# A change to a kernel

A Trainium2 kernel in raw Bass. Each change is traced through the code before it is run; then its result is given, and at the end why.

## The inputs

From the reference program:

~~~python
kernel_name = 'mk_decoder_postln_d1_seqx_r2_2adac8'
~~~

The reference program's inputs, by name, type and shape:

~~~text
x: float32 [16, 224, 512]
ctx_1024: float32 [16, 750, 512]
L0_attn_ln_gamma: float32 [512]
L0_attn_ln_beta: float32 [512]
L0_attn_w_qkv: float32 [512, 3072]
L0_attn_w_out: float32 [1024, 512]
L0_attn_log_temp: float32 [1]
L0_xattn_Wq: float32 [512, 512]
L0_xattn_bq: float32 [512]
L0_xattn_Wk: float32 [512, 512]
L0_xattn_bk: float32 [512]
L0_xattn_Wv: float32 [512, 512]
L0_xattn_bv: float32 [512]
L0_xattn_We: float32 [512, 512]
L0_xattn_be: float32 [512]
L0_ffn_ln1_weight: float32 [512]
L0_ffn_ln1_bias: float32 [512]
L0_ffn_ln2_weight: float32 [512]
L0_ffn_ln2_bias: float32 [512]
L0_ffn_qkv_weight: float32 [768, 512]
L0_ffn_proj_weight: float32 [512, 512]
L0_ffn_router_weight: float32 [512, 8]
L0_ffn_moe_w1: float32 [8, 512, 1024]
L0_ffn_moe_w2: float32 [8, 1024, 512]
~~~

## The kernel

This version passes the check below. Parts that the changes do not touch are left out, as marked.

~~~python
import math
from contextlib import ExitStack, contextmanager
import concourse.bass as bass
from concourse import mybir
F32 = mybir.dt.float32
BF16 = mybir.dt.bfloat16
I32 = mybir.dt.int32
U32 = mybir.dt.uint32
I16 = mybir.dt.int16
U8 = mybir.dt.uint8
ALU = mybir.AluOpType
ACT = mybir.ActivationFunctionType
# ... lines 13 to 17 left out
P = 128
NB, NS, D = 16, 224, 512
# ... lines 20 to 24 left out
HALF = NS // 2
NCTX, MT = 750, 6
MC = NCTX // MT
H2, DH2 = 16, 32
# ... lines 29 to 57 left out
class Chain:
    def __init__(self, eng, sem, base=0):
        self.eng, self.sem, self.base, self.n = eng, sem, base, 0
    def link(self, ins):
        ins.then_inc(self.sem, 1)
        self.n += 1
        self.eng.wait_ge(self.sem, self.base + self.n)
# ... lines 65 to 72 left out
def decoder_kernel(nc, a, out):
    V, S, G, PE = nc.vector, nc.scalar, nc.gpsimd, nc.tensor
    ctx = ExitStack()
    phase = Phases(nc)
    with ctx:
        arenas = []
        def open_arena(name, size, st):
            arenas.append((st.enter_context(nc.sbuf_tensor(name, [P, size // 4], F32)), {"low": 0, "high": size}))
            st.callback(arenas.pop)
        def own(name, shape, dt=F32, st=ctx):
            return st.enter_context(nc.sbuf_tensor(name, shape, dt))
        def sb(name, shape, dt=F32, st=ctx, side="low"):
            arena, ends = arenas[-1]
            words = -(-math.prod(shape[1:]) * SIZE[dt] // 32) * 8
            was = ends[side]
            at = was if side == "low" else was - 4 * words
            ends[side] = at + 4 * words if side == "low" else at
            now = ends[side]
            assert ends["low"] <= ends["high"], (name, ends)
            def release():
                assert ends[side] == now, f"{name} is not the last buffer"
                ends[side] = was
            st.callback(release)
            used = math.prod(shape[1:]) * SIZE[dt] // 4
            flat = arena[0:shape[0], at // 4:at // 4 + used].bitcast(dt)
            if len(shape) == 2:
                return flat
            letters = "abcd"[:len(shape) - 1]
            sizes = dict(zip(letters, shape[1:]))
            return flat.rearrange(f"p ({' '.join(letters)}) -> p {' '.join(letters)}", **sizes)
        def ps(name, shape, dt=F32, st=ctx):
            return st.enter_context(nc.psum_tensor(name, shape, dt))
# ... lines 105 to 116 left out
        ones = own("ones", [P, P])
# ... lines 118 to 128 left out
        psum = ps("psum", [P, 8, D])
# ... lines 130 to 218 left out
        def normalised(prefix, rows, stat, then=None, measured=False):
# ... lines 220 to 246 left out
        def cols(*ns):
# ... lines 248 to 475 left out
        with ExitStack() as st:
# ... lines 477 to 493 left out
            with phase("qd", "mm", "lv", "mv", "dm", "mt", "cl") as (block, (mm_done, lv_ready, moved, d_mm, max_taken, cleared)):
                @block.tensor
                def _(pe):
# ... lines 497 to 505 left out
                    def dots_of(p, b):
# ... lines 507 to 511 left out
                        for half in range(2):
                            for j in range(2):
                                at = slice(DH1 * j, DH1 * (j + 1))
                                rows = slice(b * NS + half * HALF, b * NS + (half + 1) * HALF)
# ... lines 516 to 613 left out
        with ExitStack() as st:
# ... lines 615 to 620 left out
            with phase("dq", "g0", "g1", "us", "mm", "rr", "rl", "tp", "lv", "ex", "rs", "s0", "s1") as (block, (
# ... lines 622 to 645 left out
                def _(dve):
# ... lines 647 to 650 left out
                    def below_largest(b, u, pr):
# ... lines 652 to 654 left out
                        dve.wait_ge(exp_done, n + 1)
# ... lines 656 to 672 left out
                def _(pool):
                    for n in range(NB * NP):
# ... lines 675 to 680 left out
                        G.tensor_scalar(top_g[:, n % 2, :], rm16[:, n % 2, :], col("below")[0:HALF], 1.0, ALU.add, ALU.mult).then_inc(top_ready, 1)
                @block.scalar
                def _(act):
                    act.sem_inc(exp_done, 2 * NP)
                    with act.Fori(0, NB // 2) as pair:
                        i = pair * 2
                        for u in range(2):
                            for pr in range(NP):
                                n = (i + u) * NP + pr
                                act.wait_ge(lv_ready, n + 1 + DB)
                                act.wait_ge(exp_done, n + (2 * NP - 1))
# ... lines 692 to 696 left out
                                last.then_inc(exp_done, 1)
                            act.wait_ge(exp_done, (i + u) * NP + 3 * NP)
# ... lines 699 to 739 left out
        with ExitStack() as st:
# ... lines 741 to 751 left out
            with phase("av", "l0", "l1", "sm", "ex", "ab", "tr", "at", "pv", "kp") as (block, (
# ... lines 753 to 757 left out
                def _(sp):
                    with sp.Fori(0, NB // 2) as pair:
                        for u in range(2):
                            b = pair * 2 + u
                            sp.wait_ge(exp_done, b * NP + NP)
# ... lines 763 to 768 left out
                def _(act):
# ... lines 770 to 773 left out
                    def body(b, u, first):
                        act.wait_ge(loaded[u], load_count(b, u))
                        for pr in range(NP):
                            n = b * NP + pr
                            act.wait_ge(a_ready, n + 1)
                            S.activation(e[:, pr % 2, :, :], d8[:, u, 2 * pr:2 * pr + 2, :], ACT.Exp,
                                         scale=col("minus_s_d")[0:HALF]).then_inc(exp_done, 1)
# ... lines 781 to 783 left out
                    act.sem_inc(exp_done, 2 * NP)
# ... lines 785 to 788 left out
                def _(dve):
# ... lines 790 to 794 left out
                    def body(b, u, first):
# ... lines 796 to 798 left out
                        for pr in range(NP):
                            n = b * NP + pr
                            dve.wait_ge(exp_done, n + 1 + 2 * NP)
# ... lines 802 to 815 left out
                def _(pe):
                    def values(b, u, pr):
                        n = b * NP + pr
                        pe.wait_ge(aT_ready, n + 1)
                        pe.wait_ge(kept, n + 1)
                        for j in range(2):
                            h = 2 * pr + j
                            for mt in range(2):
                                last = PE.matmul(psum[DH1 * j:DH1 * j + DH1, 4 + pr % 4, 0:NS], vb[:, u, mt, h * DH1:(h + 1) * DH1],
                                                 aT[:, pr % 2, j, mt * NS:(mt + 1) * NS], start=(mt == 0), stop=(mt == 1))
                        last.then_inc(pv_done, 1)
# ... lines 827 to 854 left out
        with ExitStack() as st:
            lv = sb("out_levels", [P, IN1 // P, LG * P], I16, st)
            with phase("ow", "lv", "oq", "mm", "ym") as (block, (levelled, oq_ready, mm_done, max_taken)):
                @block.vector
                def _(dve):
# ... lines 860 to 863 left out
                    for c in range(NCH1):
                        rows = slice(c * LG * P, (c + 1) * LG * P)
                        if c >= 1:
                            dve.wait_ge(oq_ready, c)
                        V.tensor_scalar(lv[:, :, :], oT[:, :, rows], col("off_o"), col("c_o"), ALU.add, ALU.mult).then_inc(levelled, 1)
                        dve.wait_ge(levelled, c + 1)
                        V.tensor_copy(oq[:, :, rows], lv[:, :, :]).then_inc(oq_ready, 1)
# ... lines 871 to 962 left out
        L2 = ExitStack()
        SCALE2 = 1.0 / math.sqrt(DH2)
        GH = P // DH2
        NG2 = H2 // GH
        NK = NCTX + 2
        HC = NK // 2
        TP = MT // 2
# ... lines 970 to 975 left out
        kT_h, kT_l = (own("k_T_" + n, [P, NG2, NK], F32R, L2) for n in ("high", "rest"))
        open_arena("arena_2", 96 * 1024, L2)
        We = sb("We", [P, KC, D], F32, L2)
        bias = sb("bias_qk_by_partition", [P, 2, NG2], F32, L2)
        bvT = sb("bias_v_by_partition", [P, KC], F32, L2)
        be = sb("bias_e", [HALF, D], F32, L2)
        onesb = sb("ones_bf16", [P, MC + 3], BF16, L2)
        rmx = sb("score_row_max", [HALF, 2, 2, GH], F32, L2)
        mm2 = sb("score_row_max_of_both", [HALF, 2, GH], F32, L2)
        nmx = sb("minus_row_max_two_parts", [HALF, 2, GH, DH2], BF16, L2)
        mxT = sb("minus_row_max_T", [P, NS], BF16, L2)
# ... lines 987 to 993 stand in the diff
            return a["ctx_1024"][bass.ds(b, 1)].rearrange("a (t p) d -> p (a t) d", p=MC)
        def rows_of_x1(b):
            return x1_d[bass.ts(b, NS), :].rearrange("(t p) d -> p t d", p=HALF)
        with ExitStack() as st:
            W = {n: sb(f"W{n}", [P, KC, D], F32, st) for n in "qkv"}
            with phase("w2", "w", "h", "z", "be", "bf", "r") as (block, (w_in, high, zeroed, be_mm, be_read, rows_in)):
                @block.sync
                def _(sp):
                    for n in "qkv":
                        sp.dma_start(W[n][:, :, :], a["L0_xattn_W" + n].rearrange("(k p) n -> p k n", p=P)).then_inc(w_in, 16)
                    sp.dma_start(We[:, :, :], a["L0_xattn_We"].rearrange("(k p) n -> p k n", p=P)).then_inc(w_in, 16)
# ... lines 1005 to 1007 left out
                    sp.dma_start(be[:, :], a["L0_xattn_be"].partition_broadcast(HALF)).then_inc(w_in, 16)
                    sp.dma_start(ctx_r[:, :, :], rows_of_context(0)).then_inc(rows_in, 16)
                    sp.dma_start(x1_r[:, :, :], rows_of_x1(0)).then_inc(rows_in, 16)
                    for u in range(2):
                        sp.dma_start(y2[:, u, :, :], rows_of_x1(u)).then_inc(rows_in, 16)
# ... lines 1013 to 1025 left out
                def _(dve):
# ... lines 1027 to 1029 left out
                    V.tensor_tensor(be[:, :], psum[0:HALF, 0, :], be[:, :], ALU.add)
                    for i, n in enumerate("qkv"):
                        dve.wait_ge(high, i + 1)
                        V.tensor_tensor(Wl[n][:, :, :], W[n][:, :, :], Wh[n][:, :, :].bitcast(F32), ALU.subtract)
        prob = sb("exps_by_key", [MC, TP, GH, 2 * NS], F32, L2)
        ROUNDS, ADDS = 2, 4
        some_exps = sb("exps_added_over_tiles_0_to_3_and_4_to_5", [MC, ROUNDS, GH, NS], F32, L2)
        C, Q, K, VV, O, M = "ctx", "q", "k", "v", "out", "max"
# ... lines 1038 to 1056 stand in the diff
            if unit[0] == M or unit in OF_THIS_BATCH:
                return True
            return not first if unit[0] == O else not last
        def batch_of(unit, b_before, b, b_next):
            if unit[0] == M or unit in OF_THIS_BATCH:
# ... lines 1062 to 1078 stand in the diff
                s_mm, exp_done, paired, sum_mm, av_mm, attended, o_mm, o_read, dch, r2_out)):
            y_in = (y_in0, y_in1)
            def loop(eng, first, body, final):
                first()
                body(0, 0, True, False)
# ... lines 1084 to 1087 left out
            def y_count(b, u):
                return b * 8 + (16 if u == 0 else 8)
# ... lines 1090 to 1094 left out
            def ctx_places(k, ctx_to, x_to):
# ... lines 1096 to 1100 left out
                return [(x_to[:, :, (k - MT) * HALF:(k - MT + 1) * HALF], slice(0, HALF))]
# ... lines 1102 to 1104 left out
            def _(sp):
                def load_rows(b):
                    sp.wait_ge(c_mm, b * NC2)
                    fence(sp)
                    sp.dma_start(ctx_r[:, :, :], rows_of_context(b)).then_inc(ctx_in, 16)
                    sp.dma_start(x1_r[:, :, :], rows_of_x1(b)).then_inc(x_in, 16)
# ... lines 1111 to 1117 stand in the diff
                    store(before, 1 - u)
                    if more:
                        load_rows(b + 2)
                    sp.wait_ge(r2_out, b * 16)
                    fence(sp)
                    load_y(b + 1, 1 - u)
                for here in (ctx_in, x_in, *y_in):
# ... lines 1125 to 1132 left out
                for b in (NB - 2, NB - 1):
                    store(b, b % 2)
                sp.wait_ge(r2_out, 16 * NB)
            @block.gpsimd
            def _(pool):
# ... lines 1138 to 1151 stand in the diff
                                        pool.wait_ge(paired, n * ADDS + (ADDS + 1 + s))
                                        G.tensor_tensor(some_exps[:, 0, :, :], some_exps[:, 0, :, :], prob[:, 1, :, s * NS:(s + 1) * NS],
                                                        ALU.add).then_inc(paired, 1)
            @block.tensor
            def _(pe):
                def three(to, wh, wl, xh, xl):
                    for k in range(KC):
                        PE.matmul(to, wh(k), xh(k), start=(k == 0), stop=False)
                        PE.matmul(to, wh(k), xl(k), start=False, stop=False)
                        last = PE.matmul(to, wl(k), xh(k), start=False, stop=(k == KC - 1))
                    return last
                def unit(kind, i, at, b, u):
                    if kind == M:
                        pe.wait_ge(nmx_ready, b * NG2 + (i + 1))
                        for half in range(2):
                            last = PE.transpose(psum[:, at, :].bitcast(BF16)[:, half * HALF:(half + 1) * HALF],
                                                nmx[:, half, :, :].rearrange("p j d -> p (j d)"), identb[0:HALF, 0:HALF])
                        last.then_inc(t_mm, 1)
                    elif kind == C:
                        if i == 0:
                            pe.wait_ge(ctx_in, b * 16 + 16)
                        if i == MT:
                            pe.wait_ge(x_in, b * 16 + 16)
                        n = MC if i < MT else HALF
                        to = ctx_psum(i, at)
                        for c in range(KC):
                            rows = ctx_r[:, i, c * P:(c + 1) * P] if i < MT else x1_r[:, i - MT, c * P:(c + 1) * P]
                            last = PE.transpose(to[:, c, :], rows, ident[0:n, 0:n])
                        last.then_inc(c_mm, 1)
                    elif kind == Q:
                        pe.wait_ge(c_rest, b * NC2 + NC2)
                        cols = slice(i * P, (i + 1) * P)
                        three(psum[:, at, 0:NS], lambda k: Wh["q"][:, k, cols], lambda k: Wl["q"][:, k, cols],
                              lambda k: x1T_h[:, k, :], lambda k: x1T_l[:, k, :]).then_inc(q_mm, 1)
                    elif kind == K:
                        pe.wait_ge(c_rest, b * NC2 + (MT if i % 2 else -(-HC // MC)))
                        cols = slice(i // 2 * P, (i // 2 + 1) * P)
                        keys = slice((i % 2) * HC, (i % 2 + 1) * HC)
                        three(psum[:, at, 0:HC], lambda k: Wh["k"][:, k, cols], lambda k: Wl["k"][:, k, cols],
                              lambda k: ctxT_h[:, k, keys], lambda k: ctxT_l[:, k, keys]).then_inc(k_mm, 1)
                    elif kind == VV:
                        pe.wait_ge(c_rest, b * NC2 + (i // 2 + 1))
                        keys, cols = slice(i // 2 * MC, (i // 2 + 1) * MC), slice(i % 2 * DV2, (i % 2 + 1) * DV2)
                        three(psum[0:MC, at, 0:DV2], lambda k: ctxT_h[:, k, keys], lambda k: ctxT_l[:, k, keys],
# ... lines 1196 to 1203 stand in the diff
                        pe.wait_ge(t_moved, b * NG2 + (i + 1))
                    elif kind == C:
                        pe.wait_ge(c_rest, b * NC2 + (i + 1))
                    elif kind == Q:
                        pe.wait_ge(q_moved, b * NG2 + (i + 1))
                    elif kind == K:
                        pe.wait_ge(k_moved, b * (2 * NG2) + (i + 1))
# ... lines 1211 to 1217 stand in the diff
                        return
                    earlier, back = earlier_in_bank(what, first, last)
                    if earlier is not None and back:
# ... lines 1221 to 1227 stand in the diff
                        for j in range(GH):
                            rows = slice(DH2 * j, DH2 * (j + 1))
                            last = PE.matmul(psum[0:HALF, j, 0:HC], q_[rows, g, half * HALF:(half + 1) * HALF], k_[rows, g, c * HC:(c + 1) * HC],
                                             start=(n == 0), stop=(n == 2))
                    last.then_inc(r_mm, 1)
                def scores(g, t):
                    for s in range(2):
                        keys = slice((2 * t + s) * MC, (2 * t + s + 1) * MC)
                        for n, (k_, q_) in enumerate(((kT_h, qT_h), (kT_h, qT_l), (kT_l, qT_h))):
                            for j in range(GH):
                                rows = slice(DH2 * j, DH2 * (j + 1))
                                PE.matmul(psum[0:MC, j, s * NS:(s + 1) * NS], k_[rows, g, keys], q_[rows, g, :], start=(s == 0 and n == 0), stop=False)
                    for s in range(2):
                        for j in range(GH):
                            rows = slice(DH2 * j, DH2 * (j + 1))
                            last = PE.matmul(psum[0:MC, j, s * NS:(s + 1) * NS], onesb[rows, 0:MC], mxT[rows, :], start=False, stop=(s == 1))
                    last.then_inc(s_mm, 1)
                def values(u, g, t):
                    for s in range(2):
# ... lines 1247 to 1259 stand in the diff
                    b_next, b_before = b + 1, b - 1 if not first else None
                    for g in range(NG2):
                        n = b * NG2 + g
                        more = not (last and g == NG2 - 1)
                        g_r = (g + 1) % NG2
                        def slot(i):
                            for what in WINDOWS[g][i]:
                                dense(what, b, b_next, b_before, u, first, last)
                        def next_max(i):
                            if not more:
# ... lines 1270 to 1274 left out
                            else:
                                pe.wait_ge(exp_done, n * TP + i)
                            row_max(g_r, i)
                        def next_scores(t):
                            if more:
                                pe.wait_ge(r_free, n * 4 + (4 + t + 1))
                            elif t == 0:
                                pe.wait_ge(r_free, n * 4 + 4)
                            else:
                                pe.wait_ge(exp_done, n * TP + t)
# ... lines 1285 to 1315 stand in the diff
                    for i in range(4):
                        if i >= 1:
# ... lines 1318 to 1329 stand in the diff
                def unit(kind, i, at, b, u):
                    if kind == M:
                        act.wait_ge(t_mm, b * NG2 + (i + 1))
                        S.copy(mxT[:, :], psum[:, at, :].bitcast(BF16)[:, 0:NS]).then_inc(t_moved, 1)
                    elif kind == C:
                        act.wait_ge(c_mm, b * NC2 + (i + 1))
                        for place, part_of in ctx_places(i, ctxT_h, x1T_h):
                            done = S.copy(place, ctx_psum(i, at)[:, :, part_of])
                        done.then_inc(c_high, 1)
                    elif kind == Q:
                        act.wait_ge(q_mm, b * NG2 + (i + 1))
                        S.activation(qT_h[:, i, :], psum[:, at, 0:NS], ACT.Identity, bias=bias[:, 0, i:i + 1], scale=1.0).then_inc(q_high, 1)
                    elif kind == K:
                        act.wait_ge(k_mm, b * (2 * NG2) + (i + 1))
                        S.activation(k_place(kT_h, i), psum[:, at, 0:HC], ACT.Identity, bias=bias[:, 1, i // 2:i // 2 + 1], scale=1.0).then_inc(k_high, 1)
                    elif kind == VV:
                        act.wait_ge(v_mm, b * NV2 + (i + 1))
                        S.copy(vR[:, u, i // 2, i % 2 * DV2:(i % 2 + 1) * DV2], psum[0:MC, at, 0:DV2]).then_inc(v_moved, 1)
                def body(b, u, first, last):
                    for g in range(NG2):
                        n = b * NG2 + g
                        def slot(i):
                            for what in WINDOWS[g][i]:
                                if present(what, first, last):
                                    unit(*what, bank(what), batch_of(what, b - 1, b, b + 1), 1 - u)
                        unit(M, g, bank((M, g)), b, u)
                        slot(0)
                        for t in range(TP):
                            act.wait_ge(s_mm, n * TP + (t + 1))
                            act.wait_ge(av_mm, n * TP + (t + 1))
# ... lines 1360 to 1369 stand in the diff
                PER = 4
                def unit(kind, i, at, b, u):
                    if kind == C:
                        dve.wait_ge(c_high, b * NC2 + (i + 1))
                        for (place, part_of), (high, _) in zip(ctx_places(i, ctxT_l, x1T_l), ctx_places(i, ctxT_h, x1T_h)):
                            done = V.tensor_tensor(place, ctx_psum(i, at)[:, :, part_of], high.bitcast(F32), ALU.subtract)
                        done.then_inc(c_rest, 1)
                    elif kind == Q:
                        dve.wait_ge(q_high, b * NG2 + (i + 1))
                        V.scalar_tensor_tensor(qT_l[:, i, :], psum[:, at, 0:NS], bias[:, 0, i:i + 1], qT_h[:, i, :].bitcast(F32),
                                               ALU.add, ALU.subtract).then_inc(q_moved, 1)
                    elif kind == K:
                        dve.wait_ge(k_high, b * (2 * NG2) + (i + 1))
                        V.scalar_tensor_tensor(k_place(kT_l, i), psum[:, at, 0:HC], bias[:, 1, i // 2:i // 2 + 1], k_place(kT_h, i).bitcast(F32),
                                               ALU.add, ALU.subtract).then_inc(k_moved, 1)
# ... lines 1385 to 1392 stand in the diff
                def combine(m, ch):
                    dve.wait_ge(r_free, m * 4 + 4)
# ... lines 1395 to 1443 stand in the diff
        open_arena("arena_3", ARENA_3, L3)
        NJ = P // NB
        H3, KV, DH3 = 16, 4, 32
        SCALE3 = 1.0 / math.sqrt(DH3)
# ... lines 1448 to 1459 left out
        QR = P // KV
# ... lines 1461 to 1470 left out
        with ExitStack() as st:
# ... lines 1472 to 1508 left out
            with phase("a3", "w", "pr", "wb", "w2", "io", "pp", "wm", "wv", *[f"x{i}" for i in range(RING)], "ln", "xm", "xv", "qm", "qv", "km", "kv", "vm", "vv",
# ... lines 1510 to 1527 left out
                def bank(*u):
                    return psum[:, 4 + place[u] % 4, :]
# ... lines 1530 to 1548 left out
                def _(pool):
                    G.iota(ids[:, 0, :], [[0, P]], base=0, channel_multiplier=1)
                    G.iota(ids[:, 1, :], [[1, P]], base=0, channel_multiplier=0).then_inc(iota_done, 1)
# ... lines 1552 to 1555 left out
                    for g in range(NG3):
                        for t in range(LG):
                            pool.wait_ge(o_read, g * LG + (t + 1))
                            G.tensor_tensor(xr[:, g % RING, t, :], xr[:, g % RING, t, :], raw[:, t, :], ALU.add).then_inc(base_done, 1)
                @block.tensor
                def _(pe):
                    def emptied(kind, g, i):
                        if kind == "W":
                            pe.wait_ge(w_moved, i + 1)
                        elif kind == "X":
                            pe.wait_ge(xt_moved, g * LG + (i + 1))
                        elif kind == "Q":
                            pe.wait_ge(q_moved, g * QH + (i + 1))
                        elif kind == "K":
                            pe.wait_ge(k_moved, g + 1)
                        elif kind == "V":
                            pe.wait_ge(v_moved, g + 1)
                        elif kind == "R":
                            pe.wait_ge(r_moved, g * LG + (i + 1))
                        elif kind == "L":
                            pe.wait_ge(l_moved, g + 1)
                        else:
                            pe.wait_ge(o_read, g * LG + (i + 1))
# ... lines 1579 to 1581 left out
                    def weights(n):
                        bank_free("W", 0, n)
                        to = bank("W", 0, n)
# ... lines 1585 to 1618 left out
                    def scores(g):
# ... lines 1620 to 1623 left out
                        for t in range(LG):
                            for r in range(4):
                                for c in range(KV):
                                    rows = slice(t * P + r * QR, t * P + (r + 1) * QR)
# ... lines 1628 to 1630 left out
                    def values(g):
                        pe.wait_ge(et_ready, g + 1)
                        pe.wait_ge(v_moved, g + 1)
                        for t in range(LG):
                            for c in range(KV):
                                for r in range(4):
                                    keys = slice(r * QR, (r + 1) * QR)
                                    d = slice(c * DH3, (c + 1) * DH3)
                                    at = (c * LG + t) * P
                                    last = PE.matmul(psum[d, r, t * P:(t + 1) * P], v3[keys, g % 2, t, d], score[keys, at:at + P], start=True, stop=True)
                        last.then_inc(av_mm, 1)
# ... lines 1642 to 1655 left out
                    def out(g):
                        for t in range(LG):
# ... lines 1658 to 1661 left out
                            last.then_inc(o_mm, 1)
# ... lines 1663 to 1677 left out
                def _(act):
# ... lines 1679 to 1700 left out
                    def project(g):
                        for t in range(LG):
# ... lines 1703 to 1705 left out
                            S.copy(lnT[:, :, t * P:(t + 1) * P], bank("X", g, t).rearrange("p (k n) -> p k n", k=KC)).then_inc(xt_moved, 1)
                    def queries_keys_values(g):
                        for j in range(QH):
# ... lines 1709 to 1711 left out
                            S.copy(q3[:, j, :], bank("Q", g, j)).then_inc(q_moved, 1)
                        act.wait_ge(k_mm, g + 1)
                        S.copy(k3[:, :], bank("K", g, 0)).then_inc(k_moved, 1)
# ... lines 1715 to 1717 left out
                        S.copy(v3[:, g % 2, :, :], bank("V", g, 0).rearrange("p (t n) -> p t n", t=LG)).then_inc(v_moved, 1)
                    def exps(g):
                        act.wait_ge(s_ready, g + 1)
                        S.activation(expo, expo, ACT.Exp).then_inc(exp_done, 1)
                    def attended(g):
                        act.wait_ge(av_mm, g + 1)
                        if g >= 1:
                            act.wait_ge(o_mm, g * LG)
# ... lines 1726 to 1728 left out
                    def route(g):
                        for t in range(LG):
# ... lines 1731 to 1733 left out
                            S.copy(xT2[:, t, :, :], bank("R", g, t).rearrange("p (k n) -> p k n", k=KC)).then_inc(r_moved, 1)
                        act.wait_ge(l_mm, g + 1)
                        S.copy(logit[:, g * LG:(g + 1) * LG, :], bank("L", g, 0)[:, 0:LG * E].rearrange("p (t e) -> p t e", t=LG)).then_inc(l_moved, 1)
# ... lines 1737 to 1757 left out
                def _(dve):
# ... lines 1759 to 1798 left out
                    def normed(g):
# ... lines 1800 to 1810 left out
                        V.tensor_tensor(lnx[:, :, :], lnx[:, :, :], wb1[:, 1, :].unsqueeze(1).broadcast_to([P, LG, D]), ALU.add).then_inc(ln_ready, 1)
                    def shifted(g):
# ... lines 1813 to 1818 left out
                        rows = expo.rearrange("p (x k) -> p x k", k=QR)
                        ch.link(V.tensor_reduce(mx3[:, :], rows, axis=AX.X, op=ALU.max))
                        V.tensor_tensor(rows, rows, mx3[:, :].unsqueeze(2).broadcast_to([P, LG * H3, QR]), ALU.subtract).then_inc(s_ready, 1)
                    def probabilities(g):
                        dve.wait_ge(exp_done, g + 1)
                        rows = expo.rearrange("p (x k) -> p x k", k=QR)
# ... lines 1825 to 1828 left out
                    def residual(g):
                        for t in range(LG):
                            dve.wait_ge(o_mm, g * LG + (t + 1))
                            if g >= 1:
                                dve.wait_ge(base_done, (g - 1) * LG + (t + 1))
                            V.tensor_tensor(raw[:, t, :], bank("O", g, t), xr[:, g % RING, t, :], ALU.add).then_inc(o_read, 1)
# ... lines 1835 to 1893 left out
        with ExitStack() as st:
# ... lines 1895 to 1906 left out
            with phase("sl", "id", "tp", "df", "ex", "ch", "ready", "mm", "w") as (block, (
# ... lines 1908 to 1930 left out
                def _(dve):
# ... lines 1932 to 1944 left out
                    from_, to = sums_a, sums_b
                    for back in (1, 2, 4, 8, 16):
                        ch.link(V.tensor_tensor(to[:, FRONT:, :], from_[:, FRONT:, :], from_[:, FRONT - back:FRONT + TT - back, :], ALU.add))
                        from_, to = to, from_
# ... lines 1949 to 1989 left out
        with phase("mo", "w1", "w2", "h1", "h2", "r1", "r2", "g0", "g1", "tm", "th", "tr", "fm", "ge", "gh", "gr",
# ... lines 1991 to 2057 left out
            def _(pe):
# ... lines 2059 to 2074 left out
                def body(e, v, q, b, u, more):
# ... lines 2076 to 2078 left out
                    for f in range(NF):
# ... lines 2080 to 2083 left out
                        cols = slice(f * P, (f + 1) * P)
# ... lines 2085 to 2088 left out
                    for t in range(BT):
# ... lines 2090 to 2093 left out
                        rows = slice(t * P, t * P + n)
# ... lines 2095 to 2151 left out
            def _(dve):
# ... lines 2153 to 2161 left out
                def rest_x(q, b):
                    for t in range(BT):
                        dve.wait_ge(xT_high, BT * b + t + 1)
                        cols = x_cols(q, t)
# ... lines 2166 to 2279 left out
~~~

## The check

Each version is built for the chip and then run in the instruction-level simulator with its race detector on. The run must end, and the outputs must be finite and agree with the reference within bounds. A version can fail by a data race, a semaphore race, a deadlock, NaN or inf, wrong values, a read of memory that it has not written, or a refusal by the build. The simulator fills memory that was never written with NaN and refuses most reads of bytes that still belong to an earlier tile.

## Change 1, to the kernel above

~~~diff
--- before.py
+++ after.py
@@ -987,7 +987,7 @@
         x1_r = sb("x1_rows", [HALF, 2, D], F32, L2)
         y2 = sb("x1_rows_then_out_rows", [HALF, 2, 2, D], F32, L2)
         inv = sb("inverse_sums", [P, NS], F32, L2)
-        o2T = sb("out_T", [P, NG2, NS], F32, L2)
+        o2T = sb("out_T", [P, 2, NG2, NS], F32, L2)
         vR = sb("v_rows", [MC, 2, MT, D], F32, L2)
         ctx_r = sb("ctx_rows", [MC, MT, D], F32, L2)
         def rows_of_context(b):
@@ -1038,19 +1038,25 @@
         NC2 = MT + 2
         NV2 = 2 * MT
         DV2 = D // 2
+        NO2 = 4
         WINDOWS = (
-            (((Q, 3),), ((K, 6),), ((K, 7),), ((O, 0),), ((C, 0), (C, 1)), ((O, 1),), ((C, 2), (C, 3))),
-            (((C, 4), (C, 5)), ((K, 0),), ((C, 6), (C, 7)), ((K, 1),), ((VV, 0),), ((VV, 1), (VV, 2)), ((Q, 0),)),
-            (((Q, 1),), ((K, 2),), ((VV, 3),), ((K, 3),), ((VV, 4),), ((VV, 5),), ((VV, 6),)),
-            (((Q, 2),), ((K, 4),), ((VV, 7),), ((K, 5),), ((VV, 8),), ((VV, 9), (VV, 10)), ((VV, 11),)),
+            (((K, 6),), ((K, 7),), ((Q, 3), (C, 0)), ((O, 0),), ((VV, 0), (C, 1)), ((VV, 1), (C, 2))),
+            (((VV, 2), (C, 3)), ((O, 1),), ((VV, 3), (C, 4)), ((K, 0),), ((VV, 4), (C, 5)), ((VV, 5), (C, 6))),
+            (((VV, 6), (C, 7)), ((K, 1),), ((O, 2),), ((VV, 7), (Q, 0)), ((K, 2),), ((O, 3),)),
+            (((K, 3),), ((VV, 8), (Q, 1)), ((K, 4),), ((VV, 9), (Q, 2)), ((K, 5),), ((VV, 10), (VV, 11))),
         )
+        DENSE_BANKS = (4, 5, 7)
+        NDB = len(DENSE_BANKS)
+        VALUE_BANK = 6
         OF_THIS_BATCH = ((K, 6), (K, 7), (Q, 3))
         ORDER = []
         for g in range(NG2):
+            if g in (2, 3):
+                ORDER.append(None)
             ORDER.append((M, g))
             for slot in WINDOWS[g]:
                 ORDER.extend(slot)
-        assert len(ORDER) % 2 == 0
+        assert len(ORDER) % NDB == 0
         FIRST = [(C, i) for i in range(NC2)] + [(Q, 0), (K, 0), (K, 1), (Q, 1), (K, 2), (K, 3), (Q, 2), (K, 4), (K, 5)]
         FIRST += [(VV, i) for i in range(NV2)]
         def present(unit, first, last):
@@ -1062,17 +1068,23 @@
                 return b
             return b_before if unit[0] == O else b_next
         def bank(unit):
-            return 4 + ORDER.index(unit) % 2
+            return DENSE_BANKS[ORDER.index(unit) % NDB]
         def earlier_in_bank(unit, first, last):
-            at = ORDER.index(unit) - 2
-            while at >= 0 and not present(ORDER[at], first, last):
-                at -= 2
+            at = ORDER.index(unit) - NDB
+            while at >= 0 and (ORDER[at] is None or not present(ORDER[at], first, last)):
+                at -= NDB
             if at >= 0:
                 return ORDER[at], 0
             if first:
                 return None, 0
-            at = len(ORDER) + ORDER.index(unit) - 2 - 2 * (ORDER.index(unit) // 2)
+            at += len(ORDER)
+            assert ORDER[at] is not None and ORDER[at][0] != O
             return ORDER[at], 1
+        def last_in_bank(i):
+            at = len(ORDER) - NDB + i
+            while ORDER[at] is None or not present(ORDER[at], False, True):
+                at -= NDB
+            return ORDER[at]
         with phase("x2", "c", "x", "y0", "y1", "yb", "cmm", "chi", "clo", "qmm", "qhi", "qmv", "kmm", "khi", "kmv", "vmm", "vmv", "rmm", "rfr", "nmx", "tmm", "tmv",
                    "smm", "exp", "ps", "sum", "avm", "att", "omm", "ord", "dch", "st") as (block, (
                 ctx_in, x_in, y_in0, y_in1, y_ready, c_mm, c_high, c_rest, q_mm, q_high, q_moved, k_mm, k_high, k_moved, v_mm, v_moved, r_mm, r_free, nmx_ready, t_mm, t_moved,
@@ -1111,7 +1123,7 @@
                 def load_y(b, u):
                     sp.dma_start(y2[:, u, :, :], rows_of_x1(b)).then_inc(y_in[u], 16)
                 def store(b, u):
-                    sp.wait_ge(o_read, b * 2 + 2)
+                    sp.wait_ge(o_read, b * NO2 + NO2)
                     fence(sp)
                     sp.dma_start(r2_d[bass.ts(b, NS), :].rearrange("(t p) d -> p t d", p=HALF), y2[:, u, :, :]).then_inc(r2_out, 16)
                 def body(b, before, u, more):
@@ -1138,14 +1150,15 @@
                 with pool.Fori(0, NB // 2) as pair:
                     for u in range(2):
                         b = pair * 2 + u
-                        pool.wait_ge(y_in[u], y_count(b, u))
-                        G.tensor_tensor(y2[:, u, :, :], y2[:, u, :, :], be[:, :].unsqueeze(1).broadcast_to([HALF, 2, D]), ALU.add).then_inc(y_ready, 1)
                         for g in range(NG2):
                             n = b * NG2 + g
                             for t, r in ((0, 0), (TP - 1, 1)):
                                 pool.wait_ge(exp_done, n * TP + (t + 1))
                                 pool.wait_ge(sum_mm, n * ROUNDS + (r + 1))
                                 G.tensor_tensor(some_exps[:, r, :, :], prob[:, t, :, 0:NS], prob[:, t, :, NS:2 * NS], ALU.add).then_inc(paired, 1)
+                                if g == 0 and r == 0:
+                                    pool.wait_ge(y_in[u], y_count(b, u))
+                                    G.tensor_tensor(y2[:, u, :, :], y2[:, u, :, :], be[:, :].unsqueeze(1).broadcast_to([HALF, 2, D]), ALU.add).then_inc(y_ready, 1)
                                 if r == 0:
                                     pool.wait_ge(exp_done, n * TP + 2)
                                     for s in range(2):
@@ -1196,8 +1209,9 @@
                               lambda k: Wh["v"][:, k, cols], lambda k: Wl["v"][:, k, cols]).then_inc(v_mm, 1)
                     else:
                         pe.wait_ge(attended, b * NG2 + NG2 + 2)
+                        rows, cols = slice(i // 2 * HALF, (i // 2 + 1) * HALF), slice(i % 2 * DV2, (i % 2 + 1) * DV2)
                         for g in range(NG2):
-                            last = PE.matmul(psum[0:HALF, at, :], o2T[:, g, i * HALF:(i + 1) * HALF], We[:, g, :], start=(g == 0), stop=(g == NG2 - 1))
+                            last = PE.matmul(psum[0:HALF, at, 0:DV2], o2T[:, u, g, rows], We[:, g, cols], start=(g == 0), stop=(g == NG2 - 1))
                         last.then_inc(o_mm, 1)
                 def emptied(kind, i, b):
                     if kind == M:
@@ -1211,7 +1225,7 @@
                     elif kind == VV:
                         pe.wait_ge(v_moved, b * NV2 + (i + 1))
                     else:
-                        pe.wait_ge(o_read, b * 2 + (i + 1))
+                        pe.wait_ge(o_read, b * NO2 + (i + 1))
                 def dense(what, b, b_next, b_before, u, first, last):
                     kind, i = what
                     if not present(what, first, last):
@@ -1221,7 +1235,7 @@
                         emptied(*earlier, batch_of(earlier, None, b_before, b))
                     elif earlier is not None:
                         emptied(*earlier, batch_of(earlier, b_before, b, b_next))
-                    unit(kind, i, bank(what), batch_of(what, b_before, b, b_next), u)
+                    unit(kind, i, bank(what), batch_of(what, b_before, b, b_next), 1 - u)
                 def row_max(g, i):
                     half, c = i // 2, i % 2
                     for n, (q_, k_) in enumerate(((qT_h, kT_h), (qT_h, kT_l), (qT_l, kT_h))):
@@ -1247,13 +1261,13 @@
                         mt = 2 * t + s
                         for j in range(GH):
                             h = g * GH + j
-                            last = PE.matmul(psum[DH2 * j:DH2 * (j + 1), 6 + g % 2, 0:NS], vR[:, u, mt, h * DH2:(h + 1) * DH2],
+                            last = PE.matmul(psum[DH2 * j:DH2 * (j + 1), VALUE_BANK, 0:NS], vR[:, u, mt, h * DH2:(h + 1) * DH2],
                                              prob[:, t, j, s * NS:(s + 1) * NS], start=(mt == 0), stop=False)
                     last.then_inc(av_mm, 1)
                 def sums(n, g, r):
                     pe.wait_ge(paired, n * ADDS + (ADDS + 3 + r))
                     for j in range(GH):
-                        last = PE.matmul(psum[DH2 * j:DH2 * (j + 1), 6 + g % 2, NS:2 * NS], ones[0:MC, 0:DH2], some_exps[:, r, j, :],
+                        last = PE.matmul(psum[DH2 * j:DH2 * (j + 1), VALUE_BANK, NS:2 * NS], ones[0:MC, 0:DH2], some_exps[:, r, j, :],
                                          start=False, stop=(r == ROUNDS - 1))
                     last.then_inc(sum_mm, 1)
                 def body(b, u, first, last):
@@ -1285,31 +1299,30 @@
                             if t == 0:
                                 pe.wait_ge(t_moved, n + 1)
                             scores(g, t)
-                        def next_values(t):
-                            if t == 0:
-                                pe.wait_ge(attended, n + 1)
-                                if g == 0:
-                                    pe.wait_ge(v_moved, b * NV2 + NV2)
-                            pe.wait_ge(exp_done, n * TP + (t + 1))
-                            values(u, g, t)
-                            if t == TP - 1:
-                                sums(n, g, 0)
+                        def values_and_sums():
+                            pe.wait_ge(attended, n + 2)
+                            if g == 0:
+                                pe.wait_ge(v_moved, b * NV2 + NV2)
+                            for t in range(TP):
+                                pe.wait_ge(exp_done, n * TP + (t + 1))
+                                values(u, g, t)
+                            for r in range(ROUNDS):
+                                sums(n, g, r)
                         next_max(0)
                         dense((M, g), b, b_next, b_before, u, first, last)
                         slot(0)
-                        if not (first and g == 0):
-                            sums(n - 1, (g - 1) % NG2, 1)
                         for t in range(TP):
                             next_scores(t)
                             slot(2 * t + 1)
                             next_max(t + 1)
-                            slot(2 * t + 2)
-                            next_values(t)
+                            if t < TP - 1:
+                                slot(2 * t + 2)
+                        values_and_sums()
                 def first():
                     for i, (kind, j) in enumerate(FIRST):
-                        if i >= 2:
-                            emptied(*FIRST[i - 2], 0)
-                        unit(kind, j, 4 + i % 2, 0, 0)
+                        if i >= NDB:
+                            emptied(*FIRST[i - NDB], 0)
+                        unit(kind, j, DENSE_BANKS[i % NDB], 0, 0)
                     pe.wait_ge(v_moved, NV2)
                     pe.wait_ge(q_moved, NG2 - 1)
                     pe.wait_ge(k_moved, 2 * NG2 - 2)
@@ -1318,12 +1331,13 @@
                             pe.wait_ge(r_free, i)
                         row_max(0, i)
                 def final():
-                    sums(NB * NG2 - 1, NG2 - 1, 1)
-                    for i in range(2):
-                        if i == 0:
-                            pe.wait_ge(o_read, 2 * NB - 2)
-                            pe.wait_ge(t_moved, NB * NG2)
-                        unit(O, i, 4 + i, NB - 1, 1)
+                    for i in range(NO2):
+                        if i < NDB:
+                            earlier = last_in_bank(i)
+                            emptied(*earlier, batch_of(earlier, NB - 2, NB - 1, None))
+                        else:
+                            emptied(O, i - NDB, NB - 1)
+                        unit(O, i, DENSE_BANKS[i % NDB], NB - 1, 1)
                 loop(pe, first, body, final)
             @block.scalar
             def _(act):
@@ -1360,10 +1374,11 @@
                             act.wait_ge(paired, n * ADDS + (1, 3, 4)[t])
                             S.activation(prob[:, t, :, :], score_psum(MC, 2 * NS), ACT.Exp, scale=SCALE2).then_inc(exp_done, 1)
                             slot(2 * t + 1)
-                            slot(2 * t + 2)
+                            if t < TP - 1:
+                                slot(2 * t + 2)
                 def first():
                     for i, (kind, j) in enumerate(FIRST):
-                        unit(kind, j, 4 + i % 2, 0, 0)
+                        unit(kind, j, DENSE_BANKS[i % NDB], 0, 0)
                 loop(act, first, body, lambda: None)
             @block.vector
             def _(dve):
@@ -1385,8 +1400,9 @@
                     elif kind == O:
                         if i == 0:
                             dve.wait_ge(y_ready, b + 1)
-                        dve.wait_ge(o_mm, b * 2 + (i + 1))
-                        V.tensor_tensor(y2[:, u, i, :], psum[0:HALF, at, :], y2[:, u, i, :], ALU.add).then_inc(o_read, 1)
+                        dve.wait_ge(o_mm, b * NO2 + (i + 1))
+                        to = y2[:, u, i // 2, i % 2 * DV2:(i % 2 + 1) * DV2]
+                        V.tensor_tensor(to, psum[0:HALF, at, 0:DV2], to, ALU.add).then_inc(o_read, 1)
                 def reduce_max(m, i):
                     dve.wait_ge(r_mm, m * 4 + (i + 1))
                     return V.tensor_reduce(rmx[:, i // 2, i % 2, :], score_psum(HALF, HC), axis=AX.X, op=ALU.max).then_inc(r_free, 1)
@@ -1395,49 +1411,53 @@
                     ch.link(V.tensor_tensor(mm2[:, :, :], rmx[:, :, 0, :], rmx[:, :, 1, :], ALU.max))
                     ch.link(V.tensor_scalar(nmx[:, :, :, 0], mm2[:, :, :], -1.0, None, ALU.mult))
                     V.scalar_tensor_tensor(nmx[:, :, :, 1], mm2[:, :, :], -1.0, nmx[:, :, :, 0], ALU.mult, ALU.subtract).then_inc(nmx_ready, 1)
-                def attend(n, g, ch):
+                def attend(n, g, u, ch):
                     dve.wait_ge(sum_mm, n * ROUNDS + 2 * ROUNDS)
-                    ch.link(V.reciprocal(inv[:, :], psum[:, 6 + g % 2, NS:2 * NS]))
-                    V.tensor_tensor(o2T[:, g, :], psum[:, 6 + g % 2, 0:NS], inv[:, :], ALU.mult).then_inc(attended, 1)
+                    ch.link(V.reciprocal(inv[:, :], psum[:, VALUE_BANK, NS:2 * NS]))
+                    V.tensor_tensor(o2T[:, u, g, :], psum[:, VALUE_BANK, 0:NS], inv[:, :], ALU.mult).then_inc(attended, 1)
                 def body(b, u, first, last):
                     for g in range(NG2):
                         n = b * NG2 + g
                         more = not (last and g == NG2 - 1)
                         ch = Chain(dve, dch, n * 3 + 2) if not first or g else Chain(dve, dch, 2)
-                        def slot(i):
-                            for what in WINDOWS[g][i]:
+                        def empty(some):
+                            for what in some:
                                 if present(what, first, last):
                                     unit(*what, bank(what), batch_of(what, b - 1, b, b + 1), 1 - u)
                         if more:
                             reduce_max(n + 1, 0)
-                        slot(0)
                         if not (first and g == 0):
-                            attend(n - 1, (g - 1) % NG2, ch)
+                            attend(n - 1, (g - 1) % NG2, u if g else 1 - u, ch)
                         else:
                             dve.sem_inc(dch, 1)
+                        empty(WINDOWS[g][0])
                         ch.n, ch.base = 0, n * 3 + 3
                         for t in range(TP):
-                            slot(2 * t + 1)
+                            of_output = [what for what in WINDOWS[g][2 * t + 1] if what[0] == O]
+                            others = [what for what in WINDOWS[g][2 * t + 1] if what[0] != O]
+                            empty(of_output)
                             if more:
                                 reduce_max(n + 1, t + 1)
-                            slot(2 * t + 2)
-                        if more:
-                            combine(n + 1, ch)
+                                if t == TP - 1:
+                                    combine(n + 1, ch)
+                            empty(others)
+                            if t < TP - 1:
+                                empty(WINDOWS[g][2 * t + 2])
                 def first():
                     dve.sem_inc(av_mm, TP)
                     dve.sem_inc(sum_mm, ROUNDS)
                     dve.sem_inc(paired, ADDS)
                     dve.sem_inc(attended, 2)
                     for i, (kind, j) in enumerate(FIRST):
-                        unit(kind, j, 4 + i % 2, 0, 0)
+                        unit(kind, j, DENSE_BANKS[i % NDB], 0, 0)
                     for i in range(4):
                         reduce_max(0, i)
                     combine(0, Chain(dve, dch))
                 def final():
                     dve.wait_ge(attended, NB * NG2 + 1)
-                    attend(NB * NG2 - 1, NG2 - 1, Chain(dve, dch, (NB * NG2 - 1) * 3 + 3))
-                    for i in range(2):
-                        unit(O, i, 4 + i, NB - 1, 1)
+                    attend(NB * NG2 - 1, NG2 - 1, 1, Chain(dve, dch, (NB * NG2 - 1) * 3 + 3))
+                    for i in range(NO2):
+                        unit(O, i, DENSE_BANKS[i % NDB], NB - 1, 1)
                 loop(dve, first, body, final)
         L2.close()
         L3 = ExitStack()
~~~

### Trace

**Step 1. Hunks in order.**
- `o2T` becomes `[P, 2, NG2, NS]`.
- `NO2 = 4`, new `WINDOWS` (six slots per group), `DENSE_BANKS = (4, 5, 7)`, `VALUE_BANK = 6`, two `None` entries in `ORDER`.
- `bank`, `earlier_in_bank` and new `last_in_bank` step by 3.
- SP `store` waits `o_read` at `b * NO2 + NO2`.
- Pool moves its `y2 += be` into group 0, after the first add.
- PE: `O` becomes four 256-column units reading `o2T[:, u, ...]`; `dense` passes `1 - u`; values and sums of all tiles run together at the group's end in bank 6; `first` and `final` use three banks.
- ACT and DVE: same slot order; DVE attends before slot 0, takes O units before `reduce_max`, and combines before the other units of the last slot.

**Step 2. Does arena_2 still hold everything?** Bytes per partition: We 8192, bias 32, bvT 32, be 2048, onesb 256, rmx 64, mm2 32, nmx 512, mxT 448, x1_r 4096, y2 8192, inv 896, o2T 7168, vR 24576, ctx_r 12288. The sum is 68832. With the three W buffers (24576) it is 93408; after their release, prob (21504) and some_exps (7168) give 97504. The limit is 98304, so 800 bytes remain and the `assert` holds.

**Step 3. ORDER by index.** 0 M0, 1 K6, 2 K7, 3 Q3, 4 C0, 5 O0, 6 VV0, 7 C1, 8 VV1, 9 C2, 10 M1, 11 VV2, 12 C3, 13 O1, 14 VV3, 15 C4, 16 K0, 17 VV4, 18 C5, 19 VV5, 20 C6, 21 None, 22 M2, 23 VV6, 24 C7, 25 K1, 26 O2, 27 VV7, 28 Q0, 29 K2, 30 O3, 31 None, 32 M3, 33 K3, 34 VV8, 35 Q1, 36 K4, 37 VV9, 38 Q2, 39 K5, 40 VV10, 41 VV11. Length 42 is divisible by 3. Backward wraps land on 39, 40 or 41, which are K5, VV10, VV11; the new assertion accepts them.

**Step 4. Are producers ahead of consumers?** VV(i) needs C(i//2): VV0 at 6 after C0 at 4, VV2 at 11 after C1 at 7, VV6 at 23 after C3 at 12, VV10 at 40 after C5 at 18. K0 needs four C units (C3 at 12, K0 at 16); K1 needs six (C5 at 18, K1 at 25); Q0 needs all eight (C7 at 24, Q0 at 28). Each kind stays in numeric order, so the cumulative counts keep their meaning.

**Step 5. Are single-buffered operands overwritten too early?** C0 replaces `ctxT` of batch b; the last readers K6 and K7 sit at 1 and 2. The ACT copy waits for `c_mm` of C0, and the Trainium skill (TensorE page) says matmuls complete in program order, so those reads are over. Q3 at 3 precedes C6 at 20 for `x1T`. K0 in group 1 follows `scores(0)`; K2 in group 2 follows `scores(1)`; K4 and Q2 in group 3 follow `scores(2)`; K6 in the next group 0 follows `scores(3)`. For `row_max(0)` in group 3, K0, K1 and Q0 are already issued. The waits of `next_max(0)` are left out; the counts available there suffice for those operands. VV0 writes `vR[:, 1 - u]` after the previous batch's `values`, earlier on PE.

**Step 6. Can PE wait for a DVE unit that DVE reaches only later?** DVE takes "others" of slot 2t+1 after `reduce_max(n + 1, t + 1)`, whose matmul PE issues after that slot. A hang needs a unit whose bank predecessor or operand is in the same odd slot. Odd slots hold at most two units and predecessors are three back.
- Group 0: O0 (slot 3) waits for K7 (slot 1), handled after `reduce_max(1)`, issued before slot 2.
- Group 1: VV5 (slot 5) waits for K0 (slot 3); `next_max(2)` has gone out.
- Group 2: Q0 (slot 3) waits for K1 (slot 1).
- Group 3: VV11 (slot 5) waits for Q2 (slot 3).
M(g+1) needs `nmx_ready`, now raised before slot 5's others. No cycle appears.

**Step 7. Bank 6 with one copy.** `attended` starts at 2 and is 2+n after `attend(n - 1)`. `values_and_sums` waits `attended >= n + 2`, so the reciprocal and product of the previous group are finished before PE writes bank 6. On DVE, `attend(n - 1)` waits `sum_mm >= 2n + 2`; sums start from 2 and group n-1 brings that count at the end of its own PE pass. At n = 0 attend is skipped and 2 >= 2 holds. The matmul at `mt == 0` clears the bank's bits by quadrant, per the skill's PSUM page; the sums' columns are then overwritten at r = 0 and added at r = 1, with no other group open there.

**Step 8. prob, some_exps and Pool.** ACT's exp for tile t waits `av_mm >= n*TP + t + 1`; with the initial 3 that is `values(n-1, t)`, already issued. Sums wait `paired` at 4n+7 and 4n+8, matching DVE's initial 4 plus Pool's third and fourth adds. The third and fourth adds depend on exps 2 and 3 only, plus `y_in` in group 0. Load of y for b+1 follows store b-1, which needs O3 of b-1 in group 2 of batch b. Pool asks for it in batch b+1: no loop.

**Step 9. o2T halves and O indices.** In body b, `attend(..., u if g else 1 - u)` puts group 3 of b-1 into half 1-u and groups 0 to 2 of b into u. PE's O for b-1 gets `1 - u` and waits `attended >= (b-1)*4 + 6 = 4b + 2`, which is `attend(4b - 1)`. Rewriting half u in body b follows DVE's O3 of b-2, which waited for `o_mm`. O0..O3 cover half i//2 and columns i%2; DVE writes the same quarter of `y2[:, 1 - u]`, after `y_ready >= b`. Counts 4b+i+1 agree in PE, DVE and SP.

**Step 10. First and last trips.** In the first body, `earlier_in_bank` may return None; `first` has waited for v_moved 12, q_moved 3, k_moved 6, and every bank's last FIRST unit is a VV. In the last body next-batch units vanish: M1 (10) falls back to K6, M2 (22) to O1, O2 (26) to O0, O3 (30) to Q3, M3 (32) to O2. `final` gives O3 of batch 14, M2, M3 for banks 4, 5, 7, then O0 of batch 15 for the fourth unit. Final attend has u = 1 and batch 15 is odd. The dch chain: attend 3n+3, combine to 3n+5 = 3(n+1)+2, final base 3(N-1)+3, with N the group count.

**Step 11. Operand legality.** O writes 112 by 256 fp32 in one bank; DVE adds one PSUM and one SBUF operand. M in bank 7 uses the same bf16 view. `ctx_psum` is left out, but takes `at`; 4 × 125 columns fit a bank. Nothing breaks here.

**Step 12. Weighing.** No fault was met. The riskiest new access is PE rewriting bank 6 every group while DVE reads it; `pe.wait_ge(attended, n + 2)` closes it. Left-out waits of `next_max(0)` and of the SP loop remain a small doubt. The forecast is that the version should pass.

Verdict before the run: it passes the check (chance of passing: 88 in 100).

### Result

The version passed the check. It also gave the right result on a Trainium2 chip.

## Why change 1 passed

A near version failed with a data race:

~~~text
RaceCondition: Single-core race (core 0)
WRITE(arena_2) without proper synchronization with prior op READ(arena_2) which is PE instruction #6181, but this WRITE is only synchronized with PE instructions through #6130.
Prior Instruction I-10070 :  PE Matmult wait:S[x2_att]>=6 out=[dt.float32@psum_set+2560:[[4096, 112], [1, 256]]] in=[dt.float32@arena_2_set+256:[[24576, 128], [1, 256]], dt.float32@arena_2_set+6200:[[24576, 128], [1, 112]]] start_tensor_calc=True stop_tensor_calc=False tile_size=(128, 128) tile_position=(0, 0) 
[cut]
~~~

From that version to this one:

~~~diff
--- before.py
+++ after.py
@@ -988,5 +988,5 @@
         y2 = sb("x1_rows_then_out_rows", [HALF, 2, 2, D], F32, L2)
         inv = sb("inverse_sums", [P, NS], F32, L2)
-        o2T = sb("out_T", [P, NG2, NS], F32, L2)
+        o2T = sb("out_T", [P, 2, NG2, NS], F32, L2)
         vR = sb("v_rows", [MC, 2, MT, D], F32, L2)
         ctx_r = sb("ctx_rows", [MC, MT, D], F32, L2)
@@ -1212,5 +1212,5 @@
                         rows, cols = slice(i // 2 * HALF, (i // 2 + 1) * HALF), slice(i % 2 * DV2, (i % 2 + 1) * DV2)
                         for g in range(NG2):
-                            last = PE.matmul(psum[0:HALF, at, 0:DV2], o2T[:, g, rows], We[:, g, cols], start=(g == 0), stop=(g == NG2 - 1))
+                            last = PE.matmul(psum[0:HALF, at, 0:DV2], o2T[:, u, g, rows], We[:, g, cols], start=(g == 0), stop=(g == NG2 - 1))
                         last.then_inc(o_mm, 1)
                 def emptied(kind, i, b):
@@ -1236,5 +1236,5 @@
                     elif earlier is not None:
                         emptied(*earlier, batch_of(earlier, b_before, b, b_next))
-                    unit(kind, i, bank(what), batch_of(what, b_before, b, b_next), u)
+                    unit(kind, i, bank(what), batch_of(what, b_before, b, b_next), 1 - u)
                 def row_max(g, i):
                     half, c = i // 2, i % 2
@@ -1412,8 +1412,8 @@
                     ch.link(V.tensor_scalar(nmx[:, :, :, 0], mm2[:, :, :], -1.0, None, ALU.mult))
                     V.scalar_tensor_tensor(nmx[:, :, :, 1], mm2[:, :, :], -1.0, nmx[:, :, :, 0], ALU.mult, ALU.subtract).then_inc(nmx_ready, 1)
-                def attend(n, g, ch):
+                def attend(n, g, u, ch):
                     dve.wait_ge(sum_mm, n * ROUNDS + 2 * ROUNDS)
                     ch.link(V.reciprocal(inv[:, :], psum[:, VALUE_BANK, NS:2 * NS]))
-                    V.tensor_tensor(o2T[:, g, :], psum[:, VALUE_BANK, 0:NS], inv[:, :], ALU.mult).then_inc(attended, 1)
+                    V.tensor_tensor(o2T[:, u, g, :], psum[:, VALUE_BANK, 0:NS], inv[:, :], ALU.mult).then_inc(attended, 1)
                 def body(b, u, first, last):
                     for g in range(NG2):
@@ -1428,5 +1428,5 @@
                             reduce_max(n + 1, 0)
                         if not (first and g == 0):
-                            attend(n - 1, (g - 1) % NG2, ch)
+                            attend(n - 1, (g - 1) % NG2, u if g else 1 - u, ch)
                         else:
                             dve.sem_inc(dch, 1)
@@ -1456,5 +1456,5 @@
                 def final():
                     dve.wait_ge(attended, NB * NG2 + 1)
-                    attend(NB * NG2 - 1, NG2 - 1, Chain(dve, dch, (NB * NG2 - 1) * 3 + 3))
+                    attend(NB * NG2 - 1, NG2 - 1, 1, Chain(dve, dch, (NB * NG2 - 1) * 3 + 3))
                     for i in range(NO2):
                         unit(O, i, DENSE_BANKS[i % NDB], NB - 1, 1)
~~~

The place most easily broken is `o2T`. Output units of batch b-1 are now spread: O0 in group 0 of body b, O1 in group 1, O2 and O3 in group 2. Each reads all four groups of `o2T`, while DVE's attends in body b already write the next batch's values.

The near version kept one `o2T`. Its message names a PE matmult waiting `x2_att` >= 6, bank 5 (2560 / 512), the second half of `We` (offset 256), `o2T` group 0 (6200 words = 24800 bytes, where `o2T` starts). That is O1 of batch 0, in group 1 of body 1. The unsynchronised write is likely `attend(4)`, which fills group 0 at the top of group 1. DVE has by then waited for `r_mm` in `reduce_max(6, 0)` and for `sum_mm` >= 12, and PE raises both counts before it issues O1.

Now `attend(..., u if g else 1 - u, ch)` writes half u from group 1 on, while O reads half 1-u through `dense`'s `1 - u`; the attend at g = 0 writes group 3 of half 1-u, and the O units wait for it through `attended`. Half u was last read by the O units of b-2, and DVE waited `o_mm` for O3 in body b-1.

The earlier kernel had one `o2T` too: O0 and O1 both sat in group 0, and DVE's `o_mm` waits preceded group 1's attend. The rule, that a write must be ordered after earlier reads, comes from the message.

The trace in hindsight. Step 9 decided it: "Rewriting half u in body b follows DVE's O3 of b-2, which waited for `o_mm`". Step 12 ranked bank 6 as riskiest, but the near run shows `o2T` to be a real break.

One step is false. Step 8: "The third and fourth adds depend on exps 2 and 3 only". The fourth also waits `sum_mm` at 2n+2, and the third also waits `paired` (4n+6 for s = 1); the first add before them waits `sum_mm` at 2n+1. Each of these counts belongs to group n-1's sums or to Pool's own earlier adds, so no loop follows.

Steps 5 and 11 leaned on left-out lines, `next_max(0)` and `ctx_psum`, and step 12 left the SP loop open; the pass settles those doubts for the simulator, and the chip run gave the right result.

To carry over. When output units are spread over later groups, check for each of their operands whether the next batch's producer writes it before the last reader is waited for; here that needed a second half and matching u indices in writer and reader.
